# A change to a kernel

A Trainium2 kernel in Tile. Each change is traced through the code before it is run; then its result is given, and at the end why.

## The inputs

From the reference program:

~~~python
kernel_name = 'mk_conv_preact_d2_conv_nchw384_d61436'
def setup_inputs(seed: int = 0):
    np.random.seed(seed)
    _w = jnp.asarray
    def _rec_inputs():
        import jax
        import jax.numpy as jnp
        _gk = jax.random.key(seed)
        x = -0.0003483 + 1 * jax.random.normal(jax.random.fold_in(_gk, 1), (1, 384, 192, 192), jnp.float32)
        return x
    x = _rec_inputs()
    def _L0_conv_setup():
        import jax, jax.numpy as jnp
        import numpy as np
        from jax import lax
        DIM = 384
        HEADS = 8
        DS = 2
        def _topk_softmax(attn, kk):
            idx = lax.top_k(attn, kk)[1]
            mask = jax.nn.one_hot(idx, attn.shape[-1], dtype=attn.dtype).sum(-2)
            return jax.nn.softmax(jnp.where(mask > 0, attn, -jnp.inf), axis=-1)
        key = jax.random.key(seed)
        ks = jax.random.split(key, 6)
        d = DIM
        x = jax.random.normal(ks[0], (1, d, 192, 192), jnp.float32)
        w_qkv = jax.random.normal(ks[1], (3 * d, d), jnp.float32) * 0.02
        b_qkv = jnp.zeros((3 * d,), jnp.float32)
        w_dw = jax.random.normal(ks[2], (3 * d, 1, 3, 3), jnp.float32) * 0.1
        b_dw = jnp.zeros((3 * d,), jnp.float32)
        w_proj = jax.random.normal(ks[3], (d, d), jnp.float32) * 0.02
        b_proj = jnp.zeros((d,), jnp.float32)
        temperature = jnp.ones((HEADS, 1, 1), jnp.float32)
        a1 = jnp.array([0.2], jnp.float32)
        a2 = jnp.array([0.2], jnp.float32)
        a3 = jnp.array([0.2], jnp.float32)
        a4 = jnp.array([0.2], jnp.float32)
        return {'x': x, 'w_qkv': w_qkv, 'b_qkv': b_qkv, 'w_dw': w_dw, 'b_dw': b_dw, 'w_proj': w_proj, 'b_proj': b_proj, 'temperature': temperature, 'a1': a1, 'a2': a2, 'a3': a3, 'a4': a4}
    _L0_conv_all = _L0_conv_setup()
    _L0_conv_in = {k: v for k, v in _L0_conv_all.items() if k in ('w_qkv', 'b_qkv', 'w_dw', 'b_dw', 'w_proj', 'b_proj', 'temperature', 'a1', 'a2', 'a3', 'a4', )}
    del _L0_conv_all
    def _L1_conv_setup():
        import jax, jax.numpy as jnp
        import numpy as np
        STRIDE = 1
        PAD = 3
        def _dwconv(x, w, stride, pad):
            C = x.shape[1]
            return jax.lax.conv_general_dilated(x, w, window_strides=(stride, stride), padding=[(pad, pad), (pad, pad)], dimension_numbers=('NCHW', 'OIHW', 'NCHW'), feature_group_count=C)
        key = jax.random.key(seed)
        k1, k2 = jax.random.split(key)
        x = jax.random.normal(k1, (16, 384, 64, 64), dtype=jnp.float32)
        k_sz = 7
        fan_out = 1 * k_sz * k_sz
        std = np.sqrt(2.0 / fan_out).astype(np.float32)
        weight = jax.random.normal(k2, (384, 1, k_sz, k_sz), dtype=jnp.float32) * std
        return {'x': x, 'weight': weight}
    _L1_conv_all = _L1_conv_setup()
    _L1_conv_in = {k: v for k, v in _L1_conv_all.items() if k in ('weight', )}
    del _L1_conv_all
    return {
        "x": x,
        "L0_conv_w_qkv": _L0_conv_in["w_qkv"],
        "L0_conv_b_qkv": _L0_conv_in["b_qkv"],
        "L0_conv_w_dw": _L0_conv_in["w_dw"],
        "L0_conv_b_dw": _L0_conv_in["b_dw"],
        "L0_conv_w_proj": _L0_conv_in["w_proj"],
        "L0_conv_b_proj": _L0_conv_in["b_proj"],
        "L0_conv_temperature": _L0_conv_in["temperature"],
        "L0_conv_a1": _L0_conv_in["a1"],
        "L0_conv_a2": _L0_conv_in["a2"],
        "L0_conv_a3": _L0_conv_in["a3"],
        "L0_conv_a4": _L0_conv_in["a4"],
        "L1_conv_weight": _L1_conv_in["weight"],
    }
~~~

## The kernel

This version passes the check below. Parts that the changes do not touch are left out, as marked.

~~~python
from contextlib import ExitStack
import concourse.bass as bass
import concourse.tile as tile
from concourse import mybir
from concourse.masks import make_identity
from concourse._compat import with_exitstack
F32 = mybir.dt.float32
AF = mybir.ActivationFunctionType
ALU = mybir.AluOpType
AX = mybir.AxisListType
P = 128
C = 384
KT = C // P
O3 = 3 * C
CT = O3 // P
HW = 192
PS = HW // 2
# ... lines 18 to 22 left out
PR = 4
NB = PS // PR
IR = 2 * PR
BLK = IR * HW
PB = PR * PS
SUB = BLK // 512
NX = 3
GN_EPS = 1e-5
PAIR = 2 * HC
TURN = PAIR
# ... lines 33 to 41 left out
    for ct in range(KT)
# ... lines 43 to 51 left out
NT = HW // TR
# ... lines 53 to 61 left out
ONE = TOP + HALO * NQ
# ... lines 63 to 90 left out
):
# ... lines 92 to 94 left out
    const = ctx.enter_context(tc.tile_pool(name="const", bufs=1))
# ... lines 96 to 110 left out
    for kt in range(KT):
# ... lines 112 to 127 left out
    wq = const.tile([P, KT, O3], F32, name="wq")
# ... lines 129 to 158 left out
        ps = pool.tile([P, KT, n], F32, name=name)
# ... lines 160 to 172 left out
        for kt in range(KT):
# ... lines 174 to 190 left out
        ps = pool.tile([P, C], F32, name=f"af_{name}", tag=tag or f"af_{name}")
# ... lines 192 to 200 left out
    rowp = bctx.enter_context(tc.tile_pool(name="rowp", bufs=1))
    ROW = (NT + 2) * (PS + 2)
# ... lines 203 to 209 left out
    vrows, rowbuf = row_tiles(rowp, "rows", 3)
    xctx = ExitStack()
    xpool = xctx.enter_context(tc.tile_pool(name="xpool", bufs=NX))
    parkp = xctx.enter_context(tc.tile_pool(name="parkp", bufs=1))
    def load_x(b, name):
        xb = xpool.tile([P, KT, BLK], F32, name=f"{name}{b}", tag="xb")
# ... lines 216 to 236 left out
    held = {b: xpool.tile([P, KT, BLK], F32, name=f"xs{b}", tag="xb") for b in range(NX)}
# ... lines 238 to 241 left out
    more = parkp.tile([P, len(begun_qk) - 4 - len(spots), 512], F32, name="more")
# ... lines 243 to 245 left out
    rstd0 = const.tile([P, KT], F32, name="rstd0")
# ... lines 247 to 249 left out
    keep = tc.keep_in_program_order
    with tc.tile_pool(name="stp", bufs=1) as stp, tc.tile_pool(name="xsp", bufs=5) as xsp:
# ... lines 252 to 261 left out
        of = stp.tile([P, P], F32, name="of")
# ... lines 263 to 267 left out
        whole = stp.tile([P, P], F32, name="whole")
# ... lines 269 to 300 left out
        def normed(kt, ps, mid):
# ... lines 302 to 305 left out
            last = nc.vector.scalar_tensor_tensor(
                rstd, g[:, 1:2], GN_EPS, rstd, ALU.add, ALU.subtract
# ... lines 308 to 314 left out
        rest0 = (NB - NX) / NB
        most = [None] * KT
        for b in reversed(range(NB)):
            if b == NX - 1:
                most[:TWO] = [aggregate(kt, NX, NB, "most") for kt in range(TWO)]
# ... lines 320 to 333 left out
            if b < NX:
                xb = held[b][:, 0:TWO]
# ... lines 336 to 340 left out
            if b == NB - 1:
# ... lines 342 to 350 left out
        for kt in range(TWO):
            normed(kt, total(f"gs0_{kt}", 2, terms[kt]), mids[:, kt : kt + 1])
        for kt in range(TWO):
# ... lines 354 to 356 left out
        for lo, hi in ((0, 2 * C), (2 * C, O3)):
            for kt in range(TWO):
                nc.scalar.mul(wq[:, kt, lo:hi], wq[:, kt, lo:hi], rstd0[:, kt : kt + 1])
        def begin(i):
            b, ct, g = begun_qk[i]
            ps = next(large)
            rows = held[b].rearrange("p t (r c) -> p t r c", c=HW)
            for kt in range(TWO):
                keep(
                    nc.tensor.matmul(
                        ps, wq[:, kt, ct * P : (ct + 1) * P], rows[:, kt, :, g * 64 : (g + 1) * 64],
                        start=(kt == 0), stop=(kt == TWO - 1), skip_group_check=True,
# ... lines 369 to 377 left out
        kt = TWO
        mid = mids[:, kt : kt + 1]
        for b in [*range(NB - 2, NX, -2), NX, *reversed(range(NX))]:
            n = 2 if b > NX else 1
            if b == NX - 1:
                most = aggregate(kt, NX, NB, "most")
                ps = total(
                    "gs_mid0_2", 1,
                    [(sel(1, 2), means[1]), (shared[:, P:], me), (whole, most[:, 0:1])],
# ... lines 387 to 392 left out
            if b < NX:
                xb = held[b][:, kt]
# ... lines 395 to 400 left out
        ps = total("gs0_2", 2, [(sel(1, 2), ds[1]), (shared[:, P:], de), (whole, d)])
        stats0, settled = normed(kt, ps, mid)
        nc.vector.tensor_tensor(chmean[:, kt : kt + 1], d[:, 0:1], mid, ALU.add)
        bias_ps = next(small)
        def leave(ct, kt):
            keep(
                nc.tensor.matmul(
                    bias_ps[:, ct : ct + 1], wq[:, kt, ct * P : (ct + 1) * P],
                    mean0[:, kt : kt + 1], start=False, stop=(ct == CT - 1 and kt == KT - 1),
                    skip_group_check=True,
                )
            )
        keep(
            nc.tensor.matmul(
                bias_ps[:, 0:CT], ident, none, start=True, stop=False, skip_group_check=True
            )
        )
        for ct in range(2 * KT):
            for kt in range(TWO):
                leave(ct, kt)
    for i in range(3):
        w = wq[:, TWO, i * C : (i + 1) * C]
        nc.scalar.mul(w, w, rstd0[:, TWO : TWO + 1])
    with tc.issue_after(loaded):
        whole = (C - TURN) // P
        nc.sync.dma_start(
            wp[:, 0:whole], wprojT[TURN : TURN + whole * P].rearrange("(t p) o -> p t o", p=P)
        )
        over = C - TURN - whole * P
        nc.sync.dma_start(wp[0:over, whole], wprojT[C - over :])
        nc.sync.dma_start(wp[over:P, whole], wprojT[0:TURN])
# ... lines 432 to 436 left out
    def fill(dst, ct, *shape):
# ... lines 438 to 443 left out
        nc.scalar.mul(dst, src, negb[:, ct : ct + 1])
    def row_borders(tiles):
        for ct, t in enumerate(tiles):
            fill(t[:, :, 0 : PS + 2 : PS + 1], 2 * KT + ct, NT + 2, 2)
            fill(t[:, 0, :], 2 * KT + ct, PS + 2)
            fill(t[:, NT + 1, :], 2 * KT + ct, PS + 2)
# ... lines 450 to 453 left out
    def image_rows(ct, b, t0, nt):
        return bass.AP(
            x.tensor,
            x.offset + (ct * P * HW + t0 * TR + b * RB) * HW,
            [[HW * HW, P], [TR * HW, nt], [1, RB * HW]],
        )
    def convolve(i, t0, ct, xb, pin):
        b, rows = order[i], place(i)
        o = (2 * KT + ct) * P
        ps = pv.tile([P, UT, 512], F32, name=f"pv{b}_{t0}_{ct}", tag="pv")
        for u in range(UT):
            for kt in range(KT):
                pin(
                    nc.tensor.matmul(
                        ps[:, u, 0 : RB * HW], wq[:, kt, o : o + P], xb[:, u, kt, :],
# ... lines 469 to 471 left out
        pin(
            nc.vector.tensor_reduce(
                rows[ct][:, 1 + t0 : 1 + t0 + UT, 1 : PS + 1],
                ps[:, :, 0 : RB * HW].rearrange("p u (a w b) -> p u w a b", a=2, b=2),
# ... lines 476 to 479 left out
    with ExitStack() as bx:
        padp = bx.enter_context(tc.tile_pool(name="padp", bufs=1))
        qkp = bx.enter_context(tc.tile_pool(name="qkp", bufs=5))
        trp = bx.enter_context(tc.tile_pool(name="trp", bufs=1))
        gwp = bx.enter_context(tc.tile_pool(name="gwp", bufs=1))
        def weights(kt, i0, i1):
            g = gwp.tile([P, GR, GQ, TR], F32, name=f"g{kt}_{i0}", tag="g")
# ... lines 487 to 498 left out
            yield
# ... lines 500 to 527 left out
        with tc.issue_after(loaded):
            for kt in range(KT):
                cs = slice(kt * P, (kt + 1) * P)
                for f in (ONE, BOT + HALO * NQ):
# ... lines 532 to 535 left out
                    for k in range(2):
                        one = f + k == ONE
                        nc.sync.dma_start(
                            sh[f + k - TOP, cs], z[:, 0:RUN] if one else z[:, RUN : 2 * RUN]
                        )
        rings = [
            padp.tile([P, 2, 3 * PR + 2, PS + 2], F32, name=f"ring{pair}") for pair in range(KT)
# ... lines 543 to 545 left out
        def pinned(ins):
            keep(ins)
            while ins.ins.engine == mybir.EngineType.PE and between and next(between[0], between) is between:
                between.pop(0)
            return ins
        def pooled(b, ct, xb, taps):
            rows = xb.rearrange("p t (r c) -> p t r c", c=HW)
            t = ring[ct]
            r0 = 1 + b % 3 * PR
            for g in range(3):
                begun, there = sums_qk.pop((b, ct, g), (None, False))
                ps = begun
                if not there:
                    ps = next(large)
                    if begun is not None:
                        nc.scalar.copy(ps, begun)
                for kt in range(KT) if begun is None else (TWO,):
                    ins = nc.tensor.matmul(
                        ps,
                        wq[:, kt, ct * P : (ct + 1) * P],
# ... lines 566 to 568 left out
                        skip_group_check=begun is not None,
# ... lines 570 to 580 left out
                some(taps, 2)
        def biases():
# ... lines 583 to 585 left out
            nc.vector.tensor_tensor(negb, bias_ps[:, 0:CT], bq, ALU.subtract)
            nc.vector.tensor_tensor(bdb, sumd, negb, ALU.mult)
            nc.vector.tensor_tensor(bdb, bd, bdb, ALU.subtract)
            for ct in range(2 * KT):
                fill(ring[ct][:, :, 0 : PS + 2 : PS + 1], ct, 3 * PR + 2, 2)
                fill(ring[ct][:, 0, :], ct, PS + 2)
        def bordered(b, ct):
            t = ring[ct]
            row = slice(1, PS + 1)
            if b % 3 == 0 and b > 0:
                nc.scalar.copy(t[:, 3 * PR + 1, row], t[:, 1, row])
            if b == NB - 1:
                fill(t[:, 3 * PR + 1, :], ct, PS + 2)
            elif b % 3 == 2:
                nc.scalar.copy(t[:, 0, row], t[:, 3 * PR, row])
        def depthwise(b, ct, dst, pin):
            r0 = b % 3 * PR
            acc = sum_bank(b)[:, 0:C].rearrange("p (r c) -> p r c", c=PS)
            for tap in range(9):
                i, j = divmod(tap, 3)
                src = ring[ct][:, r0 + i : r0 + i + PR, j : j + PS]
                w = wd[:, ct, tap : tap + 1]
                if tap == 0:
                    pin(
                        nc.vector.tensor_scalar(
                            acc, src, w, bdb[:, ct : ct + 1], ALU.mult, ALU.add
                        )
                    )
                else:
                    into = dst if tap == 8 else acc
                    pin(nc.vector.scalar_tensor_tensor(into, src, w, acc, ALU.mult, ALU.add))
                yield
        def some(taps, n):
            for _ in range(n):
                next(taps, None)
# ... lines 621 to 623 left out
        def turned(side, turns):
            for a in range(P // Q):
                for f in range(P // Q):
                    nc.sync.dma_start(
                        side[f * Q : (f + 1) * Q].rearrange("p c (t n) -> p (c t) n", n=P)[
# ... lines 629 to 634 left out
                    yield
        def products(b, sides):
            nonlocal multiplied
            for j in range(PB // P):
                for lo in range(0, C, PAIR):
                    multiplied = keep(
                        nc.tensor.matmul(
# ... lines 642 to 645 left out
                            stop=(b == NB - 1 and j == PB // P - 1),
                            skip_group_check=True,
                        )
                    ).ins
                    yield
        nc.tensor.matmul(
            grams, z[:, RUN : RUN + P], z[:, RUN : RUN + grams.shape[1]], start=True, stop=False,
            skip_group_check=True,
        )
        multiplied = sum_pool = None
        turning = {}
        sides = {}
        def sum_bank(b):
            if sum_pool is not None:
                return sum_pool.tile([P, C], F32, name=f"acc{b}", tag="tr")
# ... lines 661 to 666 stand in the diff
                if next(waiting[0], waiting) is waiting:
                    waiting.pop(0)
                else:
                    n -= 1
        def squared(b, ct, flat):
# ... lines 672 to 680 stand in the diff
            s, t = divmod(ct, KT)
            if (b, s) not in turning:
                turning[b, s] = [
                    trp.tile(
                        [P, PB // P, KT, P], F32, name=f"turns{b}_{s}", tag=f"turns{s}"
                    ), 0
                ]
            flat = dst.rearrange("p h w -> p (h w)")
            ins = nc.vector.transpose(
                turning[b, s][0][:, :, t], flat.rearrange("p (c n) -> p c n", n=P)
# ... lines 691 to 697 stand in the diff
                    pass
        MOVED = (0, 4)
        turn_of_part = 0
        begun_dw, ready = {}, []
        def unit(b, ct, tap):
            nonlocal turn_of_part
            if tap == 0:
                begun_dw[b, ct] = qkp.tile([P, PR, PS], F32, name=f"qk{b}_{ct}", tag="qk")
            dst = begun_dw[b, ct]
            flat = dst.rearrange("p h w -> p (h w)")
            r0 = b % 3 * PR
            i, j = divmod(tap, 3)
            src = ring[ct][:, r0 + i : r0 + i + PR, j : j + PS]
            w = wd[:, ct, tap : tap + 1]
            if tap == 0:
                keep(
                    nc.scalar.activation(
                        dst, src, AF.Identity, bias=bdb[:, ct : ct + 1], scale=w
                    )
                )
            else:
                part = parts[turn_of_part % len(parts)]
                turn_of_part += 1
                keep(nc.scalar.mul(part.rearrange("p (h w) -> p h w", w=PS), src, w))
# ... lines 722 to 735 stand in the diff
                    dst = begun_dw.pop((b, ct))
# ... lines 737 to 743 stand in the diff
                        into = dst if tap == 8 else acc
                        keep(
                            nc.vector.scalar_tensor_tensor(
                                into, src, w, before, ALU.mult, ALU.add
                            )
                        )
                        before = acc
                        if tap == 8:
                            transposed(b, ct, dst)
                        yield
        def finish(b, ct, dst, taps):
            some(taps, 9)
            transposed(b, ct, dst)
            fill_in(99)
        rn = const.tile([P, 2 * KT], F32, name="rn")
        rkb = const.tile([P, C], F32, name="rkb")
        def norms():
            nc.vector.tensor_reduce(rn, ssq, AX.X, ALU.add)
            nc.gpsimd.tensor_tensor(rn, rn, halfpos, ALU.pow)
            nc.vector.tensor_scalar_max(rn, rn, 1e-12)
            nc.vector.reciprocal(rn, rn)
            tps = ptr.tile([P, C], F32, name="tps", tag="tr")
            for t in range(KT):
                keep(
                    nc.tensor.matmul(
                        tps[:, t : t + 1], hsel[:, t * P : (t + 1) * P], tmpr, start=True,
                        stop=True,
                    )
                )
            nc.vector.tensor_tensor(rn[:, 0:KT], rn[:, 0:KT], tps[:, 0:KT], ALU.mult)
# ... lines 774 to 779 stand in the diff
            for ct in range(2 * KT):
                dst, taps = None, iter(())
                if b > 0:
                    dst = qkp.tile([P, PR, PS], F32, name=f"qk{b}_{ct}", tag="qk")
                    taps = depthwise(b - 1, ct, dst, lambda ins: ins)
                if b == 0 and ct < 2:
                    if ct == 0:
                        pooled(b, 0, xb, taps)
                        pooled(b, 1, xb, taps)
                        biases()
                else:
                    pooled(b, ct, xb, taps)
                bordered(b, ct)
                if last is not None:
                    finish(*last)
# ... lines 795 to 874 stand in the diff
            product(bank_of(n), wq_of(0, 2 * pair), block_of(xbs[b], 0, 0, half), True)
            keep(nc.scalar.copy((bank_b0, bank_b1)[n % 2][:, 0:HN], bank_of(n)[:, 0:HN]))
        def second(n):
# ... lines 878 to 893 stand in the diff
        def joined(k, bank, with_, op):
            keep(nc.vector.tensor_tensor(added[:, k], bank[:, 0:HN], with_, op))
# ... lines 896 to 902 stand in the diff
                loose = weights_of(b - 1)
# ... lines 904 to 928 stand in the diff
                base(n + 1)
            joined(1, into_c, shared5[n % 2], ALU.add)
            joined(1, bank_of(n), added[:, 1], ALU.max)
            joined(0, into_b, shared5[n % 2], ALU.add)
# ... lines 933 to 952 stand in the diff
            r0 = 1 + b % 3 * PR
            wide = added.rearrange("p k (h w e) -> p k h w e", w=PS // 2, e=2)
            keep(
                nc.vector.tensor_tensor(
                    rings[pair][:, :, r0 : r0 + PR, 1 + half * (PS // 2) : 1 + (half + 1) * (PS // 2)],
                    wide[:, :, :, :, 0], wide[:, :, :, :, 1], ALU.max,
# ... lines 959 to 973 stand in the diff
        ptr = psx.enter_context(tc.tile_pool(name="ptr", bufs=3, space=PSUM))
        sum_pool = ptr
        xvb = []
        for n in range(3):
            t = xpool.tile([P, 2, UT, KT, RB * HW], F32, name=f"xv_begun{n}", tag="xb")
            for k in range(2):
                i, t0 = divmod((2 * n + k) * UT, NT)
                for kt in range(KT):
                    nc.sync.dma_start(t[:, k, :, kt], image_rows(kt, order[i], t0, UT))
                xvb += [(i, t0, ct, t[:, k]) for ct in range(KT)]
        between.append(products(NB - 3, sides.pop(NB - 3)))
        for k in range(12):
            for _ in range(min(4, len(later))):
                unit(*later.pop(0))
            convolve(*xvb.pop(0), pinned)
            some(taps, 4)
            while ready:
                transposed(*ready.pop(0))
            fill_in(99)
            if len(sides.get(NB - 2, ())) == 2:
                between.append(products(NB - 2, sides.pop(NB - 2)))
        for _ in taps:
            pass
        while ready:
            transposed(*ready.pop(0))
        fill_in(99)
        for _ in range(2):
            convolve(*xvb.pop(0), pinned)
        norms()
        for _ in products(NB - 1, sides.pop(NB - 1)):
            pass
        for args in xvb:
            convolve(*args, pe_keep)
        for tiles in vrows:
            row_borders(tiles)
    xctx.close()
    def attention(ap):
# ... lines 1011 to 1018 left out
        nc.vector.tensor_tensor(scaled[0:PAIR], grams[0:PAIR], rkb[0:PAIR], ALU.mult)
# ... lines 1020 to 1024 left out
        scores = nc.vector.tensor_tensor(
            att, att, rn[:, 0:KT].unsqueeze(2).to_broadcast([P, KT, HC]), ALU.mult
        )
        yield
        rank = ap.tile([P, KT, HC], F32, name="rank")
        after = ap.tile([P, HH], F32, name="after")
# ... lines 1031 to 1034 left out
        before, behind = [ap.tile([P, KT, HC], F32, name=n) for n in ("before", "behind")]
        for mt in range(KT):
# ... lines 1037 to 1044 left out
            yield
# ... lines 1046 to 1049 left out
            yield
# ... lines 1051 to 1057 left out
            yield
            nc.vector.tensor_tensor(
                tri, tri, lower.unsqueeze(1).to_broadcast(full), ALU.mult
            )
            yield
            for t, order in ((before, "p s d e -> p s d e"), (behind, "p s d e -> p s e d")):
# ... lines 1064 to 1067 left out
                yield
        nc.vector.tensor_tensor(rank, before, behind, ALU.subtract)
# ... lines 1070 to 1074 left out
        nc.vector.scalar_tensor_tensor(
            rank[:, :, 0:HH], rank[:, :, 0:HH], float(HH), firsts, ALU.add, ALU.subtract
        )
        yield
# ... lines 1079 to 1082 left out
        nc.vector.tensor_tensor(ex, att, top.unsqueeze(2).to_broadcast(row3), ALU.subtract)
        nc.scalar.activation(ex, ex, AF.Exp)
        yield
        mix = ap.tile(row3, F32, name="mix")
        for i, kk in enumerate(KKS):
            em = ap.tile(row3, F32, name=f"em{i}", tag="em")
            nc.vector.scalar_tensor_tensor(em, rank, float(kk), ex, ALU.is_lt, ALU.mult)
            rs = ap.tile([P, KT], F32, name=f"rs{i}", tag="rs")
            nc.vector.tensor_reduce(rs, em, AX.X, ALU.add)
            nc.vector.reciprocal(rs, rs)
            nc.vector.tensor_scalar_mul(rs, rs, aw[:, i : i + 1])
            rsb = rs.unsqueeze(2).to_broadcast(row3)
            if i == 0:
                nc.vector.tensor_tensor(mix, em, rsb, ALU.mult)
            else:
                nc.vector.tensor_tensor(em, em, rsb, ALU.mult)
                nc.vector.tensor_tensor(mix, mix, em, ALU.add)
            yield
# ... lines 1101 to 1105 left out
        yield "last"
# ... lines 1107 to 1120 left out
    rowp2 = dx.enter_context(tc.tile_pool(name="rowp2", bufs=1))
    vp = dx.enter_context(tc.tile_pool(name="vp", bufs=6))
    xp2 = dx.enter_context(tc.tile_pool(name="xp2", bufs=3))
    xvp = dx.enter_context(tc.tile_pool(name="xvp", bufs=1))
    xvs = xvp.tile([P, NT, KT, RB * HW], F32, name="xv")
    H = PBC // 2
    vrows += row_tiles(rowp2, "rows2", 2)[0]
    for tiles in vrows[3:]:
        row_borders(tiles)
    def load_v(i, t0):
        xb = xvs[:, t0 : t0 + UT]
        for kt in range(KT):
# ... lines 1133 to 1135 left out
    def depthwise_v(i, ct, dys, pin=lambda ins: ins):
        b = order[i % NBC]
        if (i, ct) not in vbs:
            tag = f"vlast{i}" if i >= NBC - 1 else "vb"
            vbs[i, ct] = vp.tile(
                [P, NT, PS], F32, name=f"vb{i}_{ct}", tag=tag, bufs=KT if i >= NBC - 1 else 2 * KT
            )
        dst = vbs[i, ct]
        for dy in dys:
# ... lines 1145 to 1147 left out
            for j in range(3):
                src = rows[:, t0 : t0 + NT, j : j + PS]
                w = wd[:, 2 * KT + ct, 3 * dy + j : 3 * dy + j + 1]
                if (i, ct) in begun:
                    pin(nc.vector.scalar_tensor_tensor(dst, src, w, dst, ALU.mult, ALU.add))
                else:
                    begun.add((i, ct))
                    pin(
                        nc.vector.tensor_scalar(
                            dst, src, w, bdb[:, 2 * KT + ct : 2 * KT + ct + 1], ALU.mult, ALU.add
# ... lines 1158 to 1160 left out
    with tc.tile_pool(name="ap", bufs=1) as ap:
        chain, seen = attention(ap), []
        def advance(n):
            for _ in range(n):
                if "last" not in seen:
                    seen.append(next(chain))
# ... lines 1167 to 1174 left out
        for ct in range(KT):
            depthwise_v(1, ct, (0, 1))
        advance(99)
        xb = load_v(AHEAD, 0)
        for ct in range(KT):
            depthwise_v(AHEAD - 2, ct, (2,), keep)
            convolve(AHEAD, 0, ct, xb, keep)
        for _ in chain:
            pass
    bpm = const.tile([P, KT], F32, name="bpm")
    with tc.issue_after(settled):
        nc.vector.tensor_tensor(bpm, bp, mean0, ALU.subtract)
# ... lines 1187 to 1190 left out
    gp = dx.enter_context(tc.tile_pool(name="gp", bufs=1))
    yp = dx.enter_context(tc.tile_pool(name="yp", bufs=3))
    sxp = dx.enter_context(tc.tile_pool(name="sxp", bufs=1))
    sxs = []
    for i in range(3):
        t = sxp.tile([P, LEAD + CP * RB * RUN + LEAD], F32, name=f"sx{i}")
        nc.gpsimd.memset(t, 0.0)
        sxs.append(t)
    junk = wq[:, 0:2, 0 : RB * NT * NJ].rearrange("p k (n j) -> p k n j", j=NJ)
    def attend(i, pin=lambda ins: ins):
        b = order[i % NBC]
        vb = [vbs.pop((i, ct)).rearrange("p t c -> p (t c)") for ct in range(KT)]
        gl = gp.tile([P, KT, PBC], F32, name=f"gl{b}", tag="gl")
        for h in range(2):
            for ct in range(KT):
                dts = MEET[ct]
                ps = ptr.tile([P, C], F32, name=f"po{b}_{ct}_{h}", tag="tr")
# ... lines 1208 to 1221 left out
    def project(i, ot, gl, pin=lambda ins: ins):
        b = order[i % NBC]
        y = yp.tile([P, NT, NJ, 2], F32, name=f"y{b}_{ot}", tag="y")
        yh = y.rearrange("p (h t) j e -> p h (t j e)", h=2)
        for h in range(2):
            ps = ptr.tile([P, C], F32, name=f"pr{b}_{ot}_{h}", tag="tr")
# ... lines 1228 to 1243 left out
    def load_r(i, ot):
        if i == NBC - 1:
            return xvs[:, :, ot]
        xr = xp2.tile([P, NT, RB * HW], F32, name=f"xr{order[i % NBC]}_{ot}", tag="xr")
        nc.sync.dma_start(xr, image_rows(ot, order[i % NBC], 0, NT))
        return xr
    def residual(i, ot, y, xr, pin):
        b = order[i % NBC]
        flat = sxs[(i * KT + ot) % len(sxs)]
# ... lines 1253 to 1255 left out
        for e, f in ((1, 2), (0, 3)):
            for a in range(RB):
                pin(
                    nc.vector.tensor_tensor(
                        bass.AP(
                            flat.tensor, flat.offset + at(e) + a * RUN,
                            [flat.ap[0], [JP, NT], [1, NJ], [at(f) - at(e), 2]],
# ... lines 1263 to 1268 left out
            yield
# ... lines 1270 to 1275 left out
        for k, (e, f) in enumerate(((1, 2), (3, 0))):
            pin(
                nc.scalar.activation(
                    junk,
                    bass.AP(
                        flat.tensor, flat.offset + at(e),
                        [flat.ap[0], [at(f) - at(e), 2], [JP, RB * NT], [1, NJ]],
# ... lines 1283 to 1286 left out
            if k == 0:
                yield
        cs = slice(ot * P, (ot + 1) * P)
        def rows_of(a, nv, shift):
            o = LEAD + a * RUN + shift
            return bass.AP(
                flat.tensor, flat.offset + o, [flat.ap[0], [RB * RUN, nv], [1, RUN]]
            )
        for a in range(RB):
# ... lines 1296 to 1298 left out
            if r >= TR - HALO:
                halos.append(((r - TR + HALO) * NQ, -JP))
            if r < HALO:
                halos.append((BOT - TOP + r * NQ, JP))
# ... lines 1303 to 1314 left out
        for ct in range(KT if i > AHEAD else 0):
# ... lines 1316 to 1320 left out
        xb = load_v(i, UT)
        for ct in range(KT):
# ... lines 1323 to 1330 left out
        xb = load_v(i, 2 * UT)
# ... lines 1332 to 1338 left out
        for _ in sums[2]:
# ... lines 1340 to 1342 left out
        for ct in range(KT):
            depthwise_v(j, ct, dys[1:] if (j, ct) == (NBC - 1, 0) else dys, keep)
    before = [()] * KT
    for j in range(NBC - 2, NBC + 1):
        gl = attend(j, keep)
        after = []
# ... lines 1349 to 1358 left out
        before = after
    for ot in range(KT):
        for _ in before[ot]:
# ... lines 1362 to 1364 left out
    with ExitStack() as ex_:
        fixed = ex_.enter_context(tc.tile_pool(name="fixed", bufs=1))
        wbufs = [fixed.tile([P, CB, 2 * P], F32, name=f"w_{i}") for i in range(3)]
        early = ex_.enter_context(tc.tile_pool(name="early", bufs=1))
# ... lines 1369 to 1448 left out
        with tc.tile_pool(name="gps1", bufs=1, space=PSUM) as gps:
# ... lines 1450 to 1510 left out
        for kt in range(1, KT):
# ... lines 1512 to 1579 left out
        later = {2 * kt: kt for kt in range(1, KT)}
        for n in range(steps):
# ... lines 1582 to 1591 left out
            def sums(q, steps):
                if q not in ahead:
                    ahead[q] = pc.tile([P, 2, 512], F32, name=f"pc{n}_{q}", tag="pc")
                for k in range(2):
                    i = 2 * q + k
                    for j in steps:
                        lhs, rhs = (
# ... lines 1599 to 1690 left out
~~~

## The check

Each version is built for the chip and then run in the instruction-level simulator with its race detector on. The run must end, and the outputs must be finite and agree with the reference within bounds. A version can fail by a data race, a semaphore race, a deadlock, NaN or inf, wrong values, a read of memory that it has not written, or a refusal by the build. The simulator fills memory that was never written with NaN and refuses most reads of bytes that still belong to an earlier tile. Tile gives a tile its slot at its first write; tiles of one tag take their slots in the order in which the code first writes them, while other ready work may be reordered; a deadlock over slots is found when the kernel is built. The race detector takes semaphore waits and drains, with what follows from them, as order. Queue order serves between TensorE's matmuls and transposes, except in the row-tile case below; on another engine it does not order a compute instruction's write after an earlier compute instruction's read, whatever the distance. It also counts as data races, when nothing orders them, two engines on one PSUM bank and 32-partition quadrant, reads included; two matmuls from different row tiles of one tiling mode into one bank and quadrant; and two Pool instructions in which different Q7 cores both read or both write the same 16 partitions, the cores being counted from each operand's start partition. A wait on an engine's compute instruction covers its earlier compute instructions. Most reads of SBUF or PSUM bytes last written under another tensor's name are refused, padding included.

## Change 1, to the kernel above

~~~diff
--- before.py
+++ after.py
@@ -661,6 +661,7 @@
             return next(small) if b == 0 else bank_r
         def pe_keep(ins):
             return keep(ins) if ins.ins.engine == mybir.EngineType.PE else ins
+        odd_side = rowbuf[:, 3 * KT * ROW - PB // P * C :].rearrange("p (c n) -> p c n", n=C)
         waiting = []
         def fill_in(n):
             while n > 0 and waiting:
@@ -672,9 +673,12 @@
             squares(b, ct, flat)
             yield
         def sided(b, s, turns):
-            side = trp.tile(
-                [P, PB // P, C], F32, name=f"qkT{b}_{s}", tag=f"qkT{s}", bufs=2 - s
-            )
+            if s == 1 and b % 2 == 1:
+                side = odd_side
+            else:
+                side = trp.tile(
+                    [P, PB // P, C], F32, name=f"qkT{b}_{s}", tag=f"qkT{s}", bufs=2 - s
+                )
             sides.setdefault(b, []).append(side)
             yield from turned(side, turns)
         def transposed(b, ct, dst):
@@ -691,7 +695,7 @@
             )
             if b > 0:
                 keep(ins)
-            waiting.insert(0, squared(b, ct, flat))
+            waiting.append(squared(b, ct, flat))
             turning[b, s][1] += 1
             if turning[b, s][1] == KT:
                 for _ in sided(b, s, turning.pop((b, s))[0]):
@@ -722,14 +726,18 @@
                 keep(nc.gpsimd.tensor_tensor(flat, flat, part, ALU.add))
             if tap == 8:
                 ready.append((b, ct, dst))
-        def moved(b, s):
-            whole = [(b - 1, 0, 3 * (s - 3)), (b - 2, 4, 3 * s)][s < 3]
-            first = {2: 1, 4: 2, 5: 3, 1: 5}.get(s)
-            out = [(*whole[:2], whole[2] + k) for k in range(3)]
-            if first is not None:
-                out += [(b - 1 - (s < 2), first, k) for k in range(AHEAD_TAPS)]
-            return [u for u in out if u[0] > 0]
-        AHEAD_TAPS = 2
+        AHEAD_TAPS = (9, 2, 2, 3, 9, 3)
+        UNITS = [
+            [(0, 3), (3, 2), (5, 0), (5, 1)],
+            [(0, 4), (0, 5), (5, 2), (4, 0), (4, 1)],
+            [(0, 6), (0, 7), (0, 8), (4, 2), (4, 3), (4, 4)],
+            [(4, 5), (4, 6), (4, 7), (4, 8)],
+            [(1, 0), (1, 1), (0, 0), (0, 1)],
+            [(0, 2), (2, 0), (2, 1), (3, 0), (3, 1)],
+        ]
+        def units_of(b, s):
+            b -= 1 + (s < 4)
+            return [(b, ct, tap) for ct, tap in UNITS[s]] if b > 0 else []
         def summed_up():
             for b in range(1, NB):
                 for ct in (1, 2, 3, 5):
@@ -737,7 +745,7 @@
                     r0 = b % 3 * PR
                     acc = sum_bank(b)[:, 0:C].rearrange("p (r c) -> p r c", c=PS)
                     before = dst
-                    for tap in range(AHEAD_TAPS, 9):
+                    for tap in range(AHEAD_TAPS[ct], 9):
                         i, j = divmod(tap, 3)
                         src = ring[ct][:, r0 + i : r0 + i + PR, j : j + PS]
                         w = wd[:, ct, tap : tap + 1]
@@ -774,6 +782,71 @@
             along_free(rkb, rn[:, KT : 2 * KT], ptr, "rk", "tr", keep)
         def weights_of(b):
             return weights(*pieces[b]) if b < len(pieces) else iter(())
+        flat = more.rearrange("p k n -> p (k n)")
+        HN = PB
+        parts = [flat[:, k * HN : (k + 1) * HN] for k in range(4)]
+        parts += [rowbuf[:, (12 + k) * HN : (13 + k) * HN] for k in range(3)]
+        combos = flat[:, 4 * HN : 4 * HN + KT * 5 * P].rearrange(
+            "p (o k n) -> p o k n", k=5, n=P
+        )
+        mixes = [
+            rowbuf[:, k * 4 * HN : (k + 1) * 4 * HN].rearrange("p (k n) -> p k n", n=HN)
+            for k in range(2)
+        ]
+        shared5 = [rowbuf[:, (8 + k) * HN : (9 + k) * HN] for k in range(2)]
+        added = rowbuf[:, 10 * HN : 12 * HN].rearrange("p (k n) -> p k n", n=HN)
+        ratio = const.tile([P, 2], F32, name="ratio")
+        def wq_of(kt, ct):
+            return wq[:, kt, ct * P : (ct + 1) * P]
+        def combined():
+            keep(nc.vector.reciprocal(ratio, rstd0[:, 0:2]))
+            keep(nc.vector.tensor_tensor(ratio[:, 0:1], ratio[:, 0:1], rstd0[:, 1:2], ALU.mult))
+            keep(nc.vector.tensor_tensor(ratio[:, 1:2], ratio[:, 1:2], rstd0[:, 0:1], ALU.mult))
+            for pair in range(KT):
+                one, two = 2 * pair, 2 * pair + 1
+                s1, s2, s3, s4, a22 = [combos[:, pair, k] for k in range(5)]
+                tt = nc.gpsimd.tensor_tensor
+                keep(nc.gpsimd.tensor_scalar_mul(a22, wq_of(1, two), ratio[:, 1:2]))
+                keep(tt(s1, wq_of(0, two), a22, ALU.add))
+                keep(tt(s2, s1, wq_of(0, one), ALU.subtract))
+                keep(tt(s3, wq_of(0, one), wq_of(0, two), ALU.subtract))
+                keep(nc.gpsimd.tensor_scalar_mul(s4, s2, ratio[:, 0:1]))
+                keep(tt(s4, wq_of(1, one), s4, ALU.subtract))
+                keep(nc.gpsimd.tensor_scalar_mul(a22, a22, -1.0))
+        groups = [(b, pair, half) for b in range(2, NB) for half in range(2) for pair in range(KT)]
+        xbs = {2: held[2]}
+        def block_of(xb, kt, s, half):
+            return xb[:, kt].rearrange("p (h s w) -> p s h w", s=2, w=HW)[
+                :, s, :, half * PS : (half + 1) * PS
+            ]
+        def prescaled(b, half):
+            keep(
+                nc.scalar.mul(
+                    mixes[half][:, 0:2].rearrange("p k (h w) -> p k h w", w=PS),
+                    xbs[b][:, 1].rearrange("p (h s w) -> p s h w", s=2, w=HW)[
+                        :, :, :, half * PS : (half + 1) * PS
+                    ],
+                    ratio[:, 0:1],
+                )
+            )
+        def mixed(b, half):
+            t4, t2, t1, t3 = [
+                mixes[half][:, k].rearrange("p (h w) -> p h w", w=PS)
+                for k in range(4)
+            ]
+            b11, b12 = [block_of(xbs[b], 0, s, half) for s in range(2)]
+            tt = nc.gpsimd.tensor_tensor
+            keep(tt(t1, b12, b11, ALU.subtract))
+            keep(tt(t3, t2, b12, ALU.subtract))
+            yield
+            keep(tt(t2, t3, b11, ALU.add))
+            keep(tt(t4, t2, t4, ALU.subtract))
+        def product(ps, lhs, rhs, start=False):
+            keep(
+                nc.tensor.matmul(
+                    ps[:, 0:HN], lhs, rhs, start=start, stop=True, skip_group_check=True
+                )
+            )
         last = None
         for b in range(2):
             xb = held.pop(b)
@@ -795,80 +868,22 @@
                     last = None
                 if b > 0:
                     last = b - 1, ct, dst, taps
+                if b == 1 and ct == 2:
+                    combined()
+                    prescaled(2, 0)
+                    for _ in mixed(2, 0):
+                        pass
             if b == 0:
                 with tc.issue_after(stats0):
                     for _ in weights_of(b):
                         pass
         finish(*last)
-        flat = more.rearrange("p k n -> p (k n)")
-        HN = PB
-        parts = [flat[:, k * HN : (k + 1) * HN] for k in range(4)]
-        parts += [rowbuf[:, (16 + k) * HN : (17 + k) * HN] for k in range(2)]
-        combos = flat[:, 4 * HN : 4 * HN + KT * 5 * P].rearrange(
-            "p (o k n) -> p o k n", k=5, n=P
-        )
-        mixes = [
-            rowbuf[:, k * 4 * HN : (k + 1) * 4 * HN].rearrange("p (k n) -> p k n", n=HN)
-            for k in range(3)
-        ]
-        shared5 = [rowbuf[:, (12 + k) * HN : (13 + k) * HN] for k in range(2)]
-        added = rowbuf[:, 14 * HN : 16 * HN].rearrange("p (k n) -> p k n", n=HN)
-        ratio = const.tile([P, 2], F32, name="ratio")
-        keep(nc.vector.reciprocal(ratio, rstd0[:, 0:2]))
-        keep(nc.vector.tensor_tensor(ratio[:, 0:1], ratio[:, 0:1], rstd0[:, 1:2], ALU.mult))
-        keep(nc.vector.tensor_tensor(ratio[:, 1:2], ratio[:, 1:2], rstd0[:, 0:1], ALU.mult))
-        def wq_of(kt, ct):
-            return wq[:, kt, ct * P : (ct + 1) * P]
-        for pair in range(KT):
-            one, two = 2 * pair, 2 * pair + 1
-            s1, s2, s3, s4, a22 = [combos[:, pair, k] for k in range(5)]
-            tt = nc.gpsimd.tensor_tensor
-            keep(nc.gpsimd.tensor_scalar_mul(a22, wq_of(1, two), ratio[:, 1:2]))
-            keep(tt(s1, wq_of(0, two), a22, ALU.add))
-            keep(tt(s2, s1, wq_of(0, one), ALU.subtract))
-            keep(tt(s3, wq_of(0, one), wq_of(0, two), ALU.subtract))
-            keep(nc.gpsimd.tensor_scalar_mul(s4, s2, ratio[:, 0:1]))
-            keep(tt(s4, wq_of(1, one), s4, ALU.subtract))
-            keep(nc.gpsimd.tensor_scalar_mul(a22, a22, -1.0))
-        groups = [(b, pair, half) for b in range(2, NB) for pair in range(KT) for half in range(2)]
-        xbs = {2: held.pop(2)}
-        def block_of(xb, kt, s, half):
-            return xb[:, kt].rearrange("p (h s w) -> p s h w", s=2, w=HW)[
-                :, s, :, half * PS : (half + 1) * PS
-            ]
-        def prescaled(b, half):
-            keep(
-                nc.scalar.mul(
-                    mixes[(2 * b + half) % 3][:, 0:2].rearrange("p k (h w) -> p k h w", w=PS),
-                    xbs[b][:, 1].rearrange("p (h s w) -> p s h w", s=2, w=HW)[
-                        :, :, :, half * PS : (half + 1) * PS
-                    ],
-                    ratio[:, 0:1],
-                )
-            )
-        def mixed(b, half):
-            t4, t2, t1, t3 = [
-                mixes[(2 * b + half) % 3][:, k].rearrange("p (h w) -> p h w", w=PS)
-                for k in range(4)
-            ]
-            b11, b12 = [block_of(xbs[b], 0, s, half) for s in range(2)]
-            tt = nc.gpsimd.tensor_tensor
-            keep(tt(t1, b12, b11, ALU.subtract))
-            keep(tt(t3, t2, b12, ALU.subtract))
-            yield
-            keep(tt(t2, t3, b11, ALU.add))
-            keep(tt(t4, t2, t4, ALU.subtract))
-        def product(ps, lhs, rhs, start=False):
-            keep(
-                nc.tensor.matmul(
-                    ps[:, 0:HN], lhs, rhs, start=start, stop=True, skip_group_check=True
-                )
-            )
+        held.clear()
         def bank_of(n):
             return (bank_x, bank_y)[n % 2]
         def share(n):
             b, pair, half = groups[n]
-            product(bank_of(n), combos[:, pair, 0], mixes[(2 * b + half) % 3][:, 2], True)
+            product(bank_of(n), combos[:, pair, 0], mixes[half][:, 2], True)
             keep(nc.scalar.copy(shared5[n % 2], bank_of(n)[:, 0:HN]))
         def base(n):
             b, pair, half = groups[n]
@@ -878,16 +893,10 @@
             b, pair, half = groups[n]
             product(bank_of(n), wq_of(1, 2 * pair), block_of(xbs[b], 1, 0, half))
         taps = summed_up()
-        rate = (5, 4, 5, 5, 4, 5)
+        rate = (4, 5, 4, 4, 5, 4)
         grammed = iter(())
         loose = iter(())
         mixing = iter(())
-        prescaled(2, 0)
-        for _ in mixed(2, 0):
-            pass
-        prescaled(2, 1)
-        mixing = mixed(2, 1)
-        next(mixing)
         share(0)
         base(0)
         second(0)
@@ -896,7 +905,7 @@
         for n, (b, pair, half) in enumerate(groups):
             s = n % 6
             more_to_come = n + 1 < len(groups)
-            units = moved(b, s) if b > 2 or s > 1 else []
+            units = units_of(b, s)
             if s == 0:
                 if b + 1 < NB:
                     xbs[b + 1] = load_x(b + 1, "xq")
@@ -904,25 +913,39 @@
                 if b > 2:
                     grammed = products(b - 3, sides.pop(b - 3))
             one, two = 2 * pair, 2 * pair + 1
-            t4, t2, t1, t3 = [mixes[(2 * b + half) % 3][:, k] for k in range(4)]
+            t4, t2, t1, t3 = [mixes[half][:, k] for k in range(4)]
             s1, s2, s3, s4, a22 = [combos[:, pair, k] for k in range(5)]
             into_b, into_c, into_d = (bank_b0, bank_b1)[n % 2], bank_c, bank_d
-            number = rate[s] if b > 2 or s > 3 else (2 if b == 2 and s == 3 else 0)
+            number = rate[s] if b > 2 or s == 5 else 0
+            scaling = s == 0 or (s == 3 and b + 1 < NB)
             product(into_b, s2, t2)
             keep(nc.scalar.copy(into_c[:, 0:HN], into_b[:, 0:HN]))
-            some(grammed, 4)
+            some(grammed, 1)
             product(bank_of(n), wq_of(2, one), block_of(xbs[b], 2, 0, half))
+            some(grammed, 1)
             product(into_b, s3, t3)
+            early = int(s != 4)
+            for u in units[0:early]:
+                unit(*u)
             keep(nc.scalar.copy(into_d[:, 0:HN], into_b[:, 0:HN]))
             if more_to_come:
                 share(n + 1)
-            if s % 2 == 0 and (b > 2 or s > 0):
-                bb, p = (b, s // 2 - 1) if s else (b - 1, KT - 1)
+            if scaling:
+                mixing = (b, 1) if s == 0 else (b + 1, 0)
+                prescaled(*mixing)
+                mixing = mixed(*mixing)
+            if s in (1, 4):
+                for _ in mixing:
+                    pass
+            if s in (4, 5) or (s == 0 and b > 2):
+                bb, p = (b, s - 4) if s else (b - 1, KT - 1)
                 bordered(bb, 2 * p)
                 bordered(bb, 2 * p + 1)
             product(into_c, s4, block_of(xbs[b], 1, 1, half))
             product(into_c, wq_of(2, one), block_of(xbs[b], 2, 1, half))
-            for u in units[0:2]:
+            fill_in(1)
+            first = early if scaling else early + 2
+            for u in units[early:first]:
                 unit(*u)
             product(into_b, wq_of(2, two), block_of(xbs[b], 2, 1, half))
             if more_to_come:
@@ -933,20 +956,12 @@
             some(taps, min(1, number))
             product(into_d, a22, t4)
             product(into_d, wq_of(2, two), block_of(xbs[b], 2, 0, half))
-            fill_in(2)
-            if b + 1 < NB and s in (3, 5):
-                prescaled(b + 1, int(s == 5))
-            for u in units[2:]:
+            if scaling:
+                next(mixing)
+            for u in units[first:]:
                 unit(*u)
-            if s == 0:
-                for _ in mixing:
-                    pass
-            elif s in (1, 2):
+            if s in (2, 5):
                 next(loose, None)
-            elif b + 1 < NB:
-                if s in (3, 5):
-                    mixing = mixed(b + 1, int(s == 5))
-                next(mixing, None)
             if more_to_come:
                 second(n + 1)
             joined(0, into_d, added[:, 0], ALU.max)
@@ -959,15 +974,15 @@
                 )
             )
             some(taps, max(0, number - 1))
-            if s in (0, 3):
-                while ready:
-                    transposed(*ready.pop(0))
+            if ready and s in (3, 4):
+                transposed(*ready.pop(0))
         xbs.clear()
-        bordered(NB - 1, 2 * KT - 2)
-        bordered(NB - 1, 2 * KT - 1)
-        later = [u for s in range(3) for u in moved(NB, s)]
+        for ct in (4, 5):
+            bordered(NB - 1, ct)
+        later = [u for s in range(3) for u in units_of(NB, s)]
+        later += [(NB - 1, 1, k) for k in range(AHEAD_TAPS[1])] + units_of(NB, 3)
         for ct in (2, 0, 3, 5, 4):
-            later += [(NB - 1, ct, k) for k in range(9 if ct in MOVED else AHEAD_TAPS)]
+            later += [(NB - 1, ct, k) for k in range(AHEAD_TAPS[ct])]
         some(taps, 3)
         qx.close()
         pv = psx.enter_context(tc.tile_pool(name="pv", bufs=2, space=PSUM))
~~~

### Trace

1. The hunks, in diff order.
   - `odd_side` is a view of the last `PB // P * C` floats of `rowbuf`.
   - `sided` uses `odd_side` for s == 1 and odd b, otherwise tags `qkT0` (bufs 2) and `qkT1` (bufs 1).
   - `waiting.insert(0, …)` becomes `waiting.append(…)`.
   - `moved` becomes `UNITS`/`units_of`, and `AHEAD_TAPS` becomes per ct. This sets when `qk` tiles (qkp, bufs=5) are first written.
   - `combined`, `mixes` (now 2) and `parts` (now 7) move ahead of the first loop. The preparation runs at b == 1, ct == 2.
   - `groups` puts half outside pair. `rate`, `bordered`, `mixing`, `grammed`, `fill_in` and `ready` are re-timed.
   - The tail's `later` list is rebuilt.

2. `rowbuf` space. PB = 384, HN = 384, NB = 24. The xb slot holds 4608 floats, and `[P, 2, UT, KT, RB * HW]` matches it at UT = 2, RB = 2. The three `load_v` steps then give NT = 6, so ROW = 8·98 = 784 and 3·KT·ROW = 7056. New users end at 15·384 = 5760, and `odd_side` begins at 7056 − 1152 = 5904. They do not overlap. The view's length divides if `rowbuf` is 7056 wide; its definition is left out.

3. Do the late `parts` clobber early convolution rows? parts[4] starts at 4608. The third tile of the second row set covers 3920..4704, so the overlap starts at its float 688, inside row 7. Row 7 is `t[:, NT + 1, :]`, which `row_borders` fills after all units. This closes if `place(0)` and `place(1)` are the first two sets; `place` is left out.

4. Unit counts. UNITS has 4+5+6+4+4+5 = 28 entries and AHEAD_TAPS sums to 28. `later` is 15 + 2 + 4 + 26 = 47, and the tail issues at most 12·4 = 48. `summed_up` has 7+7+6+6 = 26 taps per block, and `rate` sums to 26.

5. Could `begun_dw.pop` precede its units? Taps start at (2,5). Running totals for s = 5,0,1,2,3,4 are 4, 8, 13, 17, 21, 26.
   - ct1 begins at s=5, after its units at s=4.
   - ct2 begins at tap 8 (s=0), units at s=5.
   - ct3 begins at tap 15 (s=2), with (3,2) at s=0.
   - ct5 begins at tap 21 (s=3), with (5,2) at s=1.

   In the tail, block 23's ct1 begins at k=4 with its units at indices 15 and 16. Its ct5 begins at k=9, with units 35..37 already issued. The order holds.

6. Ring rows. Block b overwrites block b−3 at s = pair, and the taps 0–2 of block b−2 read that block's last row. Pair 0 is finished by (b−1,5), and pair 1 at (b,0). For pair 2, (4,2) is issued at s=2 in `units[first:]`, before that group's ring write. At s=4, `early` is 0, so `bordered` of pair 0 precedes its units. This closes.

7. `mixes`. mixes[1] is scaled at s=0, finished at s=1, and read by `share` at s=2. mixes[0] for b+1 is scaled at s=3, finished at s=4, and read at s=5. `combined` reads `held[2]`, which is not popped by then. Whether `more` still holds a parked sum after (1, ct 2) depends on `begun_qk`, which is left out.

8. Sides. `products` has 3·4 = 12 steps and two are taken per group, so block b−3 ends at (b,5). Side 0 of b−2 arrives at (b,3) in the other buffer. Side 1 of b−2 arrives at (b,4) with the other parity. This closes.

9. `qk` slots: are there ever more than five tiles open? `flat` in `squared(b, ct, flat)` is a view of the `qk` tile, so a slot is free only after `squares`. Each `fill_in(1)` issues one, because an exhausted generator costs no count. From the start:
   - (2,4) and (2,5): 1, 0, 2, 3 of block 1 are written. Four open.
   - (3,0): 5 is written. Five open. ct1 is transposed late and queued.
   - (3,1): squares of 1 frees one; 4 is written. Five open.
   - (3,2): nothing waits at `fill_in(1)`. Tap 14 queues ct2.
   - (3,3): squares of 2. Four open: 0, 3, 5, 4. ct3 and ct0 are queued.
   - (3,4): squares of 3. Three open. Block 2's 1 and 0 are written. Five open. ct5 and ct4 are queued.
   - (3,5): squares of 0. Four open. `units[1:3]` writes block 2's 2. Five open: 5, 4, 1', 0', 2'.
   - Still (3,5): `units[3:]` is (3,0),(3,1), which writes 3'. That is a sixth tile.

10. Does anything earlier free the sixth slot? The next `squares`, of ct5, is at `fill_in(1)` of (4,0), after 3'. `transposed` makes no `fill_in` call, and qkp keeps `bufs=5`. The excess persists: at (4,0) one is freed and 5' is written, and at (4,1) one is freed and 4' is written.

11. Did the old timing also exceed five? There, ct1, ct0, ct2, ct3, ct4, ct5 opened at s=2,3,4,5,0,1, and `fill_in(2)` released ct1 at s=0, ct2 and ct0 at s=1, ct3 at s=2, ct5 and ct4 at s=4. The peak is five, at s=0. The old order never needed a later instruction to run first.

12. Can the scheduler pull the squaring of ct5 forward? The first write of 3' is `keep(nc.scalar.activation(dst, src, AF.Identity, …))`, pinned on ScalarE. If `squares` is a kept ScalarE instruction, it may stand behind 3', which waits for it: that would be a cycle. If it were kept on GpSimd, it would stand behind `keep(nc.gpsimd.tensor_tensor(flat, flat, part, ALU.add))` of (3,1), which needs 3'. If it is not kept, its data are ready and it may move up. The body of `squares` is left out. Almost all work in this loop is kept, and `waiting` exists to place the squares in the stream.

13. Weighing. Ring order, tap order, mixes, sides and the tail count close on the printed lines. The fault to rank first is the sixth open `qk` tile at (3,5), whose only release is a later `squares`. Unless that instruction is free to be reordered, the builder would find a slot deadlock. The forecast is a deadlock at build, with a real remaining chance of a pass through an unpinned `squares`.

Verdict before the run: it deadlocks (chance of passing: 40 in 100).

### Result

The version deadlocked.

~~~text
DeadlockException: Deadlock detected!
Tile qk2_5_1492 (needed by I-1493, InstActivation from kernel.py::718) is waiting for a slot of tag 'qk' of pool 'qkp' (bufs=5); all of that tag's slots are held by qk1_4_1242, qk2_0_1388, qk2_1_1375, qk2_2_1433, qk2_3_1446.
Tile xq7_2039 (needed by I-2040, InstDMACopy from kernel.py::216) is waiting for a slot of tag 'xb' of pool 'xpool' (bufs=3); all of that tag's slots are held by xq4_1170, xq5_1460, xq6_1749.
If the tiles on a line above must be live at the same time, raise bufs= for their tag or give some of them another tag.
  line 1702, in kernel: with tile.TileContext(nc) as tc:
~~~

## Trying a fix

Steps 9 and 10 found it. I-1493 is the first write of qk2_5 at (4,0). qk1_4 and block 2's 0, 1, 2 and 3 hold all five slots; qk1_4 is squared only at (4,1). xq7 waits behind. `fill_in(1)` must release two, before the new tiles.

~~~diff
--- before.py
+++ after.py
@@ -944,5 +944,5 @@
             product(into_c, s4, block_of(xbs[b], 1, 1, half))
             product(into_c, wq_of(2, one), block_of(xbs[b], 2, 1, half))
-            fill_in(1)
+            fill_in(2)
             first = early if scaling else early + 2
             for u in units[early:first]:
~~~

Now (3,4) squares 3 and 0, and (3,5) squares 5 and 4 before 2' and 3' open. The count is four there, and five at (4,0), (4,1) and the tail's k=0, where block 22's ct5 opens after block 21 has left. No space is added. The peak is exactly five. The left-out body of `squares`, and other faults in the re-timed views that the deadlock hid, remain the risk. Chance of passing: 66 in 100.

The patched version passed the check.

The pass confirms that the release count at `fill_in` was the fault. The check ran in the simulator; the patched version was not run on a chip. The patch cures it. Where the cause says "must release two", the second release matters only at s = 4 and 5; elsewhere at most one square waits. It gives up the later placing of some squares.

## Why change 1 failed

Tiles of a tag first written in code order need each release to be within reach before the first write that takes its slot. A `qk` tile is released by its `squares`, which `fill_in` issues. Before the change `fill_in(2)` could release two per group, and with the old order of openings at most four tiles were open. The change releases one per group and moves the openings, so in code order a sixth tile is opened before a slot is free. The square of `qk1_4`, written only at (4,1), did not run ahead of the stalled activation of `qk2_5`. What held it back is not shown, because the body of `squares` is not printed.

On a chip. The build stops while the instructions are being ordered, so no program exists and nothing reaches a chip.

The trace in hindsight. Steps 9 and 10 decided it: one square per group against five slots.

Step 13 ranked the wrong tile first and tied the outcome to one release, in "Unless that instruction is free to be reordered, the builder would find a slot deadlock". `qk1_5`, whose square is written after 2_3's opening, is absent from the holders and `qk2_3` has a slot, so that square evidently got ahead; the build deadlocked all the same, at `qk2_5`, opened in (4,0), not at 3' in (3,5).

Step 12 rested on the unprinted `squares`; the result settles that 1_5's release was not stuck behind 3'. Steps 2, 3 and 7 also leaned on left-out lines, and the patched version shows no fault there in the simulator. Step 7 is also false in saying that `combined` reads `held[2]`: it reads `wq` and `rstd0`, while `prescaled(2, 0)` and `mixed(2, 0)` read that block through `xbs`.

Step 11 is false on the old timing. The last tap of ct1 was the first tap taken at s = 5, ahead of that group's `fill_in(2)`, so ct1 was released at s = 5 and not at s = 0, and the old peak was four open tiles, not five. Its conclusion, that the old order stayed within five, stands.

To carry over. When a change reschedules the first writes of tiles of one tag and the instructions that release them, count the open tiles group by group in code order against `bufs`, including the release still queued at each new first write. A release written after that write is safe only if it can be shown to run ahead of it.
